# A change to a kernel

A Trainium2 kernel in raw Bass. Each change is traced through the code before it is run; then its result is given, and at the end why.

## The inputs

From the reference program:

~~~python
kernel_name = 'mk_rec_standalone_d1_rec_r8_fdf15a'
_drawn_inputs = setup_inputs
def setup_inputs(seed: int=0):
    np.random.seed(seed)
    _w = jnp.asarray
    def _rec_inputs():
        import jax
        import jax.numpy as jnp
        _rk = jax.random.key(seed)
        r_batch_idxes = jax.random.randint(jax.random.fold_in(_rk, 1), (1024,), 28, 99986, jnp.int32)
        return r_batch_idxes
    r_batch_idxes = _rec_inputs()
    def _L0_rec_setup():
        import jax, jax.numpy as jnp
        import numpy as np
        ITEM_NUMS = 12500
        EMB_DIM = 128
        HID_DIM = 128
        N_ITEMS = 6250
        N_SESS = 6250
        N_TOTAL = N_SESS + N_ITEMS
        NNZ_S = 62500
        NNZ_A = 400000
        BATCH = 256
        N_SCORE = 6250
        key = jax.random.key(seed)
        ks = jax.random.split(key, 12)
        return {'emb_table': jax.random.normal(ks[0], (ITEM_NUMS, EMB_DIM), jnp.float32), 'W': jax.random.normal(ks[1], (EMB_DIM, HID_DIM), jnp.float32) * 0.01, 'b': jax.random.normal(ks[2], (HID_DIM,), jnp.float32) * 0.01, 'sess_vals': jax.random.uniform(ks[3], (NNZ_S,), jnp.float32), 'A_vals': jax.random.uniform(ks[4], (NNZ_A,), jnp.float32), 'batch_idxes': jax.random.randint(ks[5], (BATCH,), 0, N_TOTAL), 'item_idxes': jax.random.randint(ks[6], (N_SCORE,), 0, N_TOTAL), 'item_emb_idxes': jax.random.randint(ks[7], (N_ITEMS,), 0, ITEM_NUMS), 'sess_rows': jax.random.randint(ks[8], (NNZ_S,), 0, N_SESS), 'sess_cols': jax.random.randint(ks[9], (NNZ_S,), 0, N_ITEMS), 'A_rows': jax.random.randint(ks[10], (NNZ_A,), 0, N_TOTAL), 'A_cols': jax.random.randint(ks[11], (NNZ_A,), 0, N_TOTAL)}
    _L0_rec_all = _L0_rec_setup()
    _L0_rec_in = {k: v for k, v in _L0_rec_all.items() if k in ('emb_table', 'W', 'b', 'sess_vals', 'A_vals', 'item_idxes', 'item_emb_idxes', 'sess_rows', 'sess_cols', 'A_rows', 'A_cols')}
    del _L0_rec_all
    return {'r_batch_idxes': r_batch_idxes, 'L0_rec_emb_table': _L0_rec_in['emb_table'], 'L0_rec_W': _L0_rec_in['W'], 'L0_rec_b': _L0_rec_in['b'], 'L0_rec_sess_vals': _L0_rec_in['sess_vals'], 'L0_rec_A_vals': _L0_rec_in['A_vals'], 'L0_rec_item_idxes': _L0_rec_in['item_idxes'], 'L0_rec_item_emb_idxes': _L0_rec_in['item_emb_idxes'], 'L0_rec_sess_rows': _L0_rec_in['sess_rows'], 'L0_rec_sess_cols': _L0_rec_in['sess_cols'], 'L0_rec_A_rows': _L0_rec_in['A_rows'], 'L0_rec_A_cols': _L0_rec_in['A_cols']}
def setup_inputs(seed=0):
    import zlib
    import numpy as np
    out = dict(_drawn_inputs(seed))
    spreads = {}
    factors = {}
    for name, (base, spread) in spreads.items():
        noise = np.random.default_rng([zlib.crc32(name.encode()), seed]).standard_normal(out[name].shape)
        drawn = base * np.exp(spread * noise) if base else spread * noise
        out[name] = jnp.asarray(drawn.astype(out[name].dtype))
    for name, factor in factors.items():
        out[name] = (out[name] * factor).astype(out[name].dtype)
    return out
~~~

## The kernel

This version passes the check below. Parts that the changes do not touch are left out, as marked.

~~~python
from contextlib import ExitStack
import concourse.bass as bass
from concourse import mybir
F32 = mybir.dt.float32
I32 = mybir.dt.int32
BF16 = mybir.dt.bfloat16
ALU = mybir.AluOpType
ACT = mybir.ActivationFunctionType
AX_X = mybir.AxisListType.X
P = 128
D = 128
N_SESS = 6250
# ... lines 13 to 18 left out
Q = 32
BATCH_Q = 4
NQ = Q // BATCH_Q
U = 8
FLD = 2
OWN = 8192.0
FAR = float(1 << 20)
COL_BITS = 14
class EdgeList:
    def __init__(self, name, nnz, parts, n_rows):
# ... lines 29 to 33 left out
        self.groups = -(-self.cols // Q)
        self.bins = -(-n_rows // P)
        self.nb = self.bins + 1
        slots = Q * P + U * self.bins
        self.kblocks = -(-slots // (U * P))
        self.hi = self.kblocks * U
        units = -(-(nnz + (U - 1) * self.groups * self.bins) // U) + self.bins * (P // U - 1)
# ... lines 41 to 55 stand in the diff
BT = BATCH // P
def build_program(nc, batch_idx, emb, w, bias, sess_vals, a_vals, item_idx, item_emb_idx,
                  sess_rows, sess_cols, a_rows, a_cols, out):
    with ExitStack() as ctx:
        def sb(name, shape, dt):
            return ctx.enter_context(nc.sbuf_tensor(name, shape, dt))
        def ps(name, shape, dt=F32):
            return ctx.enter_context(nc.psum_tensor(name, shape, dt))
        def sem(name):
            return ctx.enter_context(nc.semaphore(name))
# ... lines 66 to 87 stand in the diff
        iota_hi = sb("iota_hi", [P, A.hi, FLD], F32)
# ... lines 89 to 105 stand in the diff
        low_i = sb("low_i", [P, Q], I32)
        pos_lo = sb("pos_lo", [P, Q], F32)
        pos_hi = sb("pos_hi", [P, Q], F32)
        lstart = sb("lstart", [A.nb, A.groups], F32)
        size = sb("size", [A.nb, A.groups], F32)
        gscan = sb("gscan", [A.nb, A.groups], F32)
        delta = sb("delta", [A.nb, A.groups], F32)
        ddelta = sb("ddelta", [A.nb, A.groups], F32)
        tot_i = sb("tot_i", [A.nb, 1], I32)
        tot = sb("tot", [A.nb, 1], F32)
        bstart = sb("bstart", [A.nb, 1], F32)
        cend = sb("cend", [A.nb, 1], F32)
# ... lines 118 to 123 stand in the diff
        st_dest = sb("st_dest", [P, 2, A.kblocks], I32)
# ... lines 125 to 133 stand in the diff
        w_sb = sb("w_sb", [D, D], F32)
        b_sb = sb("b_sb", [D, 1], F32)
        iidx = sb("iidx", [P, 2, IT], I32)
        bidx = sb("bidx", [P, BT], I32)
        bneg = sb("bneg", [P, IT], I32)
        cnt_ps = ps("cnt_ps", [P, 512])
        col_ps = ps("col_ps", [P, 512])
        rank_ps = [ps(f"rank_ps{i}", [P, 512]) for i in range(2)]
        bin_ps = ps("bin_ps", [P, 512])
        tr_ps = ps("tr_ps", [P, 512])
        sum_ps = [ps(f"sum_ps{i}", [P, 512]) for i in range(2)]
        s_const = sem("s_const")
        s_iota = sem("s_iota")
# ... lines 147 to 149 left out
        s_raw = [sem(f"s_raw_{L.name}") for L in LISTS]
        s_raw_free = sem("s_raw_free")
        s_zero = sem("s_zero")
        s_zeroed = sem("s_zeroed")
        s_dve = sem("s_dve")
# ... lines 155 to 161 stand in the diff
            S[-1]["st_used"] = [sem(f"st_used{h}_{L.name}") for h in range(2)]
            S[-1]["gath"] = [sem(f"gath{k}_{L.name}") for k in range(NG)]
        s_fin = {k: sem("fin_" + k) for k in ("idx", "idx_ok", "w", "item_g", "batch_g", "turned", "turned_act", "turned_dve",
                                              "h", "h_read", "o", "o_read_act", "o_read_dve", "out0", "out1")}
        s_pass = {e: sem("pass_" + e) for e in ("pool", "act", "pe", "dve", "sp")}
        item_g = sums[:, 0:IT * D].rearrange("p (t f) -> p t f", f=D)
        item_flat = edges[:, 0:N_SCORE]
# ... lines 169 to 181 left out
        def _(sp):
            sp.dma_start(iidx[0:IP, 0, :], item_emb_idx.rearrange("(p t) -> p t", t=IT)).then_inc(s_idx, 16)
            sp.dma_start(iidx[0:IP, 1, :], item_idx.rearrange("(p t) -> p t", t=IT)).then_inc(s_fin["idx"], 16)
            sp.dma_start(bidx[:, :], batch_idx.rearrange("(p t) -> p t", t=BT)).then_inc(s_fin["idx"], 16)
            sp.dma_start(w_sb[:, :], w).then_inc(s_fin["w"], 16)
            sp.dma_start(b_sb[:, :], bias.rearrange("(p a) -> p a", a=1)).then_inc(s_fin["w"], 16)
            for n, L in enumerate(LISTS):
                s = S[n]
                if n:
                    sp.wait_ge(S[n - 1]["sums_out"], 32)
                for j, src in enumerate(raw_in[n]):
                    dst = raw(j, L) if j == 2 else raw(j, L).bitcast(I32)
                    sp.dma_start(dst, src.rearrange("(p t) -> p t", t=L.cols)).then_inc(s_raw[n], 16)
# ... lines 195 to 211 stand in the diff
                    sp.dma_start(x_rows[0:full * P, :].rearrange("(b p) f -> p b f", p=P),
                                 sums[:, 0:full * D].rearrange("p (b f) -> p b f", f=D)).then_inc(s["sums_out"], 16)
                    sp.dma_start(x_rows[full * P:N_SESS, :],
                                 sums[0:rest, full * D:(full + 1) * D]).then_inc(s["sums_out"], 16)
                else:
                    half = L.bins // 2
                    for a, b in ((0, half), (half, L.bins)):
# ... lines 219 to 221 left out
            for t in range(BT):
                sp.wait_ge(s_fin["o_read_act"], OA * (t + 1))
                sp.wait_ge(s_fin["o_read_dve"], OD * (t + 1))
                sp.dma_start(out_v[t], orow[t % 2]).then_inc(s_fin[("out0", "out1")[t % 2]], 16)
            for k in ("out0", "out1"):
# ... lines 227 to 233 stand in the diff
            x_stage = store[0:IP, 0:IT * D].rearrange("p (t f) -> p t f", f=D)
            for t in range(IT):
                pool.indirect_dma_start(x_stage[:, t, :], None, emb,
                                        bass.IndirectOffsetOnAxis(iidx[0:IP, 0, t:t + 1], 0)).then_inc(s_xg, 16)
            pool.wait_ge(s_xg, 16 * IT)
            pool.dma_start(x_rows[N_SESS:N_TOTAL, :].rearrange("(p t) f -> p t f", t=IT), x_stage).then_inc(s_x, 16)
            pool.dma_start(item_rows.rearrange("(p t) f -> p t f", t=IT), x_stage).then_inc(s_x, 16)
            pool.wait_ge(s_x, 32)
# ... lines 242 to 248 stand in the diff
                    for h in range(2):
                        pool.wait_ge(s["staged"], i * 2 + h + 1)
                        pool.sem_inc(s_pass["pool"], 1)
                        for k in range(L.kblocks):
                            pool.indirect_dma_start(
# ... lines 254 to 260 stand in the diff
                        for k in range(h * HALF, (h + 1) * HALF):
                            pool.indirect_dma_start(gath[:, k, :], None, item_rows if n == 0 else x_rows,
                                                    bass.IndirectOffsetOnAxis(st_col[:, k:k + 1], 0)
# ... lines 264 to 266 left out
            for t in range(IT):
                pool.indirect_dma_start(item_g[0:IP, t, :], None, h_rows,
                                        bass.IndirectOffsetOnAxis(iidx[0:IP, 1, t:t + 1], 0)).then_inc(s_fin["item_g"], 16)
            for t in range(BT):
                pool.indirect_dma_start(batch_g[:, t, :], None, h_rows,
                                        bass.IndirectOffsetOnAxis(bidx[:, t:t + 1], 0)).then_inc(s_fin["batch_g"], 16)
        @block.scalar
        def _(act):
            act.wait_ge(s_x, 32)
            for n, L in enumerate(LISTS):
                s = S[n]
                W2 = L.hi * FLD
                act.sem_inc(s["stored"], 1)
                with act.Fori(0, L.groups) as g:
                    act.wait_ge(s["placed"], g * NQ + (NQ + 2))
                    act.sem_inc(s_pass["act"], 1)
                    act.copy(store[:, bass.ds(g * W2, W2)], bin_ps[:, 0:W2]).then_inc(s["stored"], 1)
                act.wait_ge(s["stored"], L.groups + 1)
                def stage(g, h, used):
                    act.wait_ge(s["dest"], g + 1)
                    act.sem_inc(s_pass["act"], 1)
                    if used is not None:
                        act.wait_ge(s["st_used"][h], used)
                        act.sem_inc(s_pass["act"], 1)
                    act.copy(st_dest[:, h, 0:L.kblocks], dest[:, bass.ds(g * L.kblocks, L.kblocks)])
                    act.copy(st_units[:, h, 0:W2], store[:, bass.ds(g * W2, W2)]).then_inc(s["staged"], 1)
                for h in range(2):
                    stage(h, h, None)
# ... lines 295 to 301 stand in the diff
                        for h in range(2):
# ... lines 303 to 309 stand in the diff
                act.wait_ge(s_fin["turned"], t + 1)
                act.copy(item_t[:, :, t], fin_ps[t % 2][:, 0:IP]).then_inc(s_fin["turned_act"], 1)
# ... lines 312 to 330 left out
        def _(pe):
            pe.wait_ge(s_const, 1)
            for n, L in enumerate(LISTS):
# ... lines 334 to 375 stand in the diff
                    pe.wait_ge(s["chunk_cmp"], c + 1)
                    nc.tensor.matmul(rank_ps[0][0:1, :], ones[0:L.bins, :], chunk_cmp[0:L.bins, :],
                                     start=True, stop=True).then_inc(s["chunk_bin"], 1)
                with pe.Fori(0, L.groups) as g:
                    pe.wait_ge(s["reached"], g + 1)
                    pe.sem_inc(s_pass["pe"], 1)
                    for k in range(L.kblocks):
                        last = nc.tensor.matmul(cnt_ps[:, k:k + 1], reached[0:NB, k * P:(k + 1) * P],
                                                ddelta[0:NB, bass.ds(g, 1)], start=True, stop=True)
# ... lines 385 to 396 stand in the diff
                            pe.wait_ge(s["spread"], t * 2 + h + 1)
                            pe.sem_inc(s_pass["pe"], 1)
                            pe.wait_ge(s["added"], t * NG + h * HALF + 1)
                            pe.sem_inc(s_pass["pe"], 1)
                            for k in range(h * HALF, (h + 1) * HALF):
                                pe.wait_ge(s["gath"][k], (t + 1) * 16)
                                kk = k - h * HALF
                                last = nc.tensor.matmul(sum_ps[kk // 4][:, (kk % 4) * D:(kk % 4 + 1) * D],
                                                        spread[:, k, :], gath[:, k, :], start=True, stop=True)
                            last.then_inc(s["summed"], 1)
# ... lines 407 to 429 left out
            for t in range(BT):
                for c in range(NC):
                    i = t * NC + c
                    wd = min(512, N_SCORE - c * 512)
                    if i >= 4:
                        tt, cc = divmod(i - 4, NC)
                        done = (OA, OD)[cc % 2] * tt + cc // 2 + 1
                        pe.wait_ge(s_fin[("o_read_act", "o_read_dve")[cc % 2]], done)
# ... lines 438 to 440 left out
        def _(dve):
            chain = [0]
            def link(ins):
                chain[0] += 1
                ins.then_inc(s_dve, 1)
                dve.wait_ge(s_dve, chain[0])
            dve.wait_ge(s_iota, 2)
            link(dve.tensor_copy(part_f[:, :], part_i[:, :]))
            link(dve.tensor_copy(iota_f[:, :], iota_i[:, :]))
            dve.tensor_copy(iota_bf[:, :], iota_f[:, 0:P])
            for f in range(FLD):
                dve.tensor_copy(iota_hi[:, :, f], iota_f[:, 0:A.hi])
            link(dve.tensor_scalar(rank_tmp[:, :], iota_f[:, 0:P], part_f[:, :], OWN, ALU.is_equal, ALU.mult))
            link(dve.scalar_tensor_tensor(rank_mat[:, :], iota_f[:, 0:P], part_f[:, :], rank_tmp[:, :], ALU.is_gt, ALU.add))
# ... lines 455 to 468 stand in the diff
            dve.memset(base[:, :], 0.0).then_inc(s_const, 1)
            dve.wait_ge(s_fin["idx"], 32)
            for ix, wdt in ((iidx[0:IP, 1, :], IT), (bidx[:, :], BT)):
                neg = bneg[0:ix.shape[0], 0:wdt]
                link(dve.tensor_scalar(neg, ix, 0.0, float(N_TOTAL), ALU.is_lt, ALU.mult))
                link(dve.tensor_tensor(ix, ix, neg, ALU.add))
                link(dve.tensor_scalar(ix, ix, 0.0, float(N_TOTAL - 1), ALU.max, ALU.min))
            dve.sem_inc(s_fin["idx_ok"], 1)
            for n, L in enumerate(LISTS):
# ... lines 478 to 494 stand in the diff
                link(dve.tensor_copy(bins[0:L.parts, 0:L.cols], high_i))
                link(dve.tensor_scalar(high_i, rows_i, P - 1, COL_BITS, ALU.bitwise_and, ALU.logical_shift_left))
                dve.tensor_tensor(rec[0:L.parts, 0:L.cols, 0], cols_i, high_i, ALU.add)
                link(dve.tensor_copy(rec[0:L.parts, 0:L.cols, 1], vals))
# ... lines 499 to 552 stand in the diff
                link(dve.tensor_tensor_scan(gscan[0:NB, 0:G], size[0:NB, 0:G], size[0:NB, 0:G], 0.0, ALU.add, ALU.bypass))
                link(dve.tensor_scalar(tot_i[0:NB, :], gscan[0:NB, G - 1:G], float(P // U - 1), None, ALU.add))
                link(dve.tensor_scalar(tot_i[0:NB, :], tot_i[0:NB, :], 4, None, ALU.logical_shift_right))
                dve.tensor_copy(tot[0:NB, :], tot_i[0:NB, :]).then_inc(s["totals"], 1)
                dve.tensor_tensor(delta[0:NB, 0:G], gscan[0:NB, 0:G], size[0:NB, 0:G], ALU.subtract)
                dve.tensor_scalar(last_mul[0:NB, 0:1], part_f[0:NB, :], float(L.bins), None, ALU.not_equal)
                dve.tensor_scalar(last_mul[0:NB, 1:2], part_f[0:NB, :], float(L.bins), FAR, ALU.is_equal, ALU.mult)
                dve.wait_ge(s["starts"], 1)
                link(dve.tensor_scalar(bstart[0:NB, :], cnt_ps[0:NB, 0:1], float(P // U), None, ALU.mult))
                link(dve.tensor_tensor(cend[0:NB, :], cnt_ps[0:NB, 0:1], tot[0:NB, :], ALU.add))
                link(dve.scalar_tensor_tensor(delta[0:NB, 0:G], delta[0:NB, 0:G], bstart[0:NB, :], lstart[0:NB, 0:G],
                                              ALU.add, ALU.subtract))
                dve.tensor_scalar(delta[0:NB, 0:G], delta[0:NB, 0:G], last_mul[0:NB, 0:1], last_mul[0:NB, 1:2],
# ... lines 566 to 571 stand in the diff
                    link(dve.tensor_scalar(cend_c[0:NB, :], cend[0:NB, :], -float(c * 512), None, ALU.add))
                    dve.tensor_scalar(chunk_cmp[0:NB, :], iota_f[0:NB, 0:512], cend_c[0:NB, :], None,
                                      ALU.is_ge).then_inc(s["chunk_cmp"], 1)
                    dve.wait_ge(s["chunk_bin"], c + 1)
                    link(dve.tensor_copy(binrow[:, c * 512:c * 512 + wd], rank_ps[0][0:1, 0:wd]))
                with dve.Fori(0, G) as g:
                    dve.tensor_scalar(reached[0:NB, 0:L.kblocks * P], iota_f[0:NB, 0:L.kblocks * P],
                                      lstart[0:NB, bass.ds(g, 1)], None, ALU.is_ge).then_inc(s["reached"], 1)
                    dve.wait_ge(s["dest_ps"], g + 1)
# ... lines 581 to 603 stand in the diff
                            dve.wait_ge(s["summed"], t * 2 + h + 1)
# ... lines 605 to 612 stand in the diff
                            dve.sem_inc(s_pass["dve"], 1)
                            for k in range(h * HALF, (h + 1) * HALF):
                                kk = k - h * HALF
                                b = dve.value_load(binrow[0:1, bass.ds(t * NG + k, 1)], min_val=0, max_val=L.bins)
                                dst = sums[:, bass.ds(b * D, D)]
# ... lines 618 to 623 stand in the diff
                dve.wait_ge(s_fin["turned"], t + 1)
                dve.tensor_copy(item_t[:, :, t], fin_ps[t % 2][:, 0:IP]).then_inc(s_fin["turned_dve"], 1)
# ... lines 626 to 654 left out
~~~

## The check

Each version is built for the chip and then run in the instruction-level simulator with its race detector on. The run must end, and the outputs must be finite and agree with the reference within bounds. A version can fail by a data race, a semaphore race, a deadlock, NaN or inf, wrong values, a read of memory that it has not written, or a refusal by the build. The simulator fills memory that was never written with NaN and refuses most reads of bytes that still belong to an earlier tile. The race detector takes semaphore waits and drains, with what follows from them, as order. Queue order serves between TensorE's matmuls and transposes, except in the row-tile case below; on another engine it does not order a compute instruction's write after an earlier compute instruction's read, whatever the distance. It also counts as data races, when nothing orders them, two engines on one PSUM bank and 32-partition quadrant, reads included; two matmuls from different row tiles of one tiling mode into one bank and quadrant; and two Pool instructions in which different Q7 cores both read or both write the same 16 partitions, the cores being counted from each operand's start partition. A wait on an engine's compute instruction covers its earlier compute instructions. Most reads of SBUF or PSUM bytes last written under another tensor's name are refused, padding included.

## Change 1, to the kernel above

~~~diff
--- before.py
+++ after.py
@@ -41,15 +41,17 @@
         self.blocks = -(-units * U // (P * P))
         self.chunks = self.blocks * P
         self.units = self.chunks * P // U
+        assert self.groups % 2 == 0
 SESSION = EdgeList("sess", NNZ_S, 125, N_SESS)
 ADJACENCY = EdgeList("adj", NNZ_A, 128, N_TOTAL)
 LISTS = (SESSION, ADJACENCY)
 HALF = 8
-CHAIN = 8
+CHAIN = 11
 UB = P * P // U
 NC = -(-N_SCORE // 512)
 NBC = BATCH // 512
 OA, OD = -(-NC // 2), NC // 2
+IOTA = ADJACENCY.kblocks * P
 NG = 2 * HALF
 TURNS = P // NG
 IP, IT = 125, 50
@@ -66,22 +68,23 @@
         x_rows = nc.dram_tensor("x_rows", (N_TOTAL, D), F32, kind="Internal").ap()
         item_rows = nc.dram_tensor("item_rows", (N_ITEMS, D), F32, kind="Internal").ap()
         h_rows = nc.dram_tensor("h_rows", (ADJACENCY.bins * P, D), F32, kind="Internal").ap()
-        records = [nc.dram_tensor(f"rec_{L.name}", (L.units, U * FLD), F32, kind="Internal").ap()
+        records = [nc.dram_tensor(f"rec_{L.name}", (L.units + UB, U * FLD), F32, kind="Internal").ap()
                    for L in LISTS]
         A = ADJACENCY
-        COLS = A.groups * Q
+        COLS = (A.groups + 1) * Q
         sums = sb("sums", [P, max(A.nb * D, IT * D + N_SCORE)], F32)
         edges = sb("edges", [P, COLS * FLD + COLS], F32)
         fields = edges[:, 0:COLS * FLD]
         bin_of = edges[:, COLS * FLD:]
         store = sb("store", [P, A.groups * A.hi * FLD], F32)
         zeros = sb("zeros", [P, 512], F32)
-        onehot_bin = sb("onehot_bin", [P, Q * A.nb], BF16)
+        turns_i = sb("turns_i", [1, 2], I32)
+        onehot_bin = sb("onehot_bin", [P, 2, Q * A.nb], BF16)
         NSLOT = 8
         onehot_lo = sb("onehot_lo", [P, NSLOT * P], F32)
-        placed = sb("placed", [P, NSLOT, A.hi * FLD], F32)
-        iota_i = sb("iota_i", [P, 1024], I32)
-        iota_f = sb("iota_f", [P, 1024], F32)
+        placed = sb("placed", [P, NSLOT, P], F32)
+        iota_i = sb("iota_i", [P, IOTA], I32)
+        iota_f = sb("iota_f", [P, IOTA], F32)
         part_i = sb("part_i", [P, 1], I32)
         part_f = sb("part_f", [P, 1], F32)
         iota_bf = sb("iota_bf", [P, P], BF16)
@@ -89,17 +92,20 @@
         rank_mat = sb("rank_mat", [P, P], BF16)
         rank_tmp = sb("rank_tmp", [P, P], F32)
         step = sb("step", [P, 96], BF16)
-        sel = sb("sel", [64, Q, P], F32)
+        sel = sb("sel", [P, Q, P], BF16)
         sel_base = sb("sel_base", [64, 1], F32)
         ident = sb("ident", [P, P], F32)
         before = sb("before", [P, P], F32)
         diff = sb("diff", [P, P], F32)
         ones = sb("ones", [P, 1], F32)
+        round_up = sb("round_up", [1, 1], F32)
         unit_no = sb("unit_no", [P, A.kblocks], F32)
         cnt_i = sb("cnt_i", [64, A.nb], I32)
         cnt8 = sb("cnt8", [64, A.nb], F32)
         incl = sb("incl", [64, A.nb], F32)
         base = sb("base", [64, A.nb], F32)
+        base_i = sb("base_i", [64, 2, A.nb], I32)
+        base_hl = sb("base_hl", [P, A.nb], BF16)
         pos_f = sb("pos_f", [P, Q], F32)
         pos_i = sb("pos_i", [P, Q], I32)
         tmp_i = sb("tmp_i", [P, Q], I32)
@@ -118,6 +124,7 @@
         last_mul = sb("last_mul", [A.nb, 2], F32)
         reached = sb("reached", [A.nb, A.kblocks * P], F32)
         chunk_cmp = sb("chunk_cmp", [A.nb, 512], F32)
+        ends_i = sb("ends_i", [1, 1], I32)
         cend_c = sb("cend_c", [A.nb, 1], F32)
         dest = sb("dest", [P, A.groups * A.kblocks], I32)
         st_units = sb("st_units", [P, 2, A.hi * FLD], F32)
@@ -125,9 +132,9 @@
         rec_in = sb("rec_in", [P, P * FLD], F32)
         rc_i = sb("rc_i", [P, P], I32)
         rlo_i = sb("rlo_i", [P, P], I32)
-        col_i = sb("col_i", [P, P], I32)
-        rlo_f = sb("rlo_f", [P, P], F32)
-        val_f = sb("val_f", [P, P], F32)
+        col_i = sb("col_i", [P, 2 * P], I32)
+        rlo_f = sb("rlo_f", [P, 2 * P], F32)
+        val_f = sb("val_f", [P, 2 * P], F32)
         st_col = sb("st_col", [P, NG], I32)
         gath = sb("gath", [P, NG, D], F32)
         spread = sb("spread", [P, NG, P], F32)
@@ -155,7 +162,7 @@
         S = []
         for L in LISTS:
             S.append({k: sem(f"{k}_{L.name}") for k in (
-                "onehot", "counted", "base", "ranks", "ranks_read", "places", "placed", "binned", "stored", "chain", "meta_chain",
+                "onehot", "counted", "base", "ranks", "ranks_read", "places", "placed", "binned", "stored", "chain", "meta_chain", "blocks", "done",
                 "columns", "totals", "starts", "delta", "ddelta", "chunk_cmp", "chunk_bin", "binrow",
                 "reached", "dest_ps", "dest", "staged", "rec_in", "transposed", "meta", "meta_used",
                 "st_col", "spread", "summed", "added", "sums_out")})
@@ -195,17 +202,19 @@
                 if n == 0:
                     sp.wait_ge(s_zero, 1)
                     for m, M in enumerate(LISTS):
-                        for z in range(0, M.blocks, 2):
-                            nch = min(2, M.blocks - z)
+                        for z in range(0, M.blocks + 1, 2):
+                            nch = min(2, M.blocks + 1 - z)
                             sp.dma_start(records[m][z * UB:(z + nch) * UB, :].rearrange("(p a) f -> p (a f)", p=P),
                                          zeros[:, 0:nch * P * FLD]).then_inc(s_zeroed, 16)
                 for h in range(2):
                     sp.wait_ge(s["st_used"][h], 16 * L.kblocks * (L.groups // 2))
                 rec_v = records[n].rearrange("(c u) f -> c (u f)", u=P // U)
-                with sp.Fori(0, L.blocks) as blk:
+                sp.wait_ge(s["blocks"], 1)
+                used = sp.value_load(turns_i[0:1, n:n + 1], min_val=1, max_val=L.blocks)
+                with sp.Fori(0, used + 1) as blk:
                     sp.wait_ge(s["transposed"], blk + 1)
                     sp.dma_start(rec_in[:, :], rec_v[bass.ds(blk * P, P), :]).then_inc(s["rec_in"], 16)
-                sp.wait_ge(s["added"], L.chunks + 1)
+                sp.wait_ge(s["done"], 1)
                 if n == 0:
                     full = N_SESS // P
                     rest = N_SESS - full * P
@@ -227,7 +236,7 @@
                 sp.wait_ge(s_fin[k], 16 * (BT // 2))
         @block.gpsimd
         def _(pool):
-            pool.iota(iota_i[:, :], pattern=[[1, 1024]], base=0, channel_multiplier=0).then_inc(s_iota, 1)
+            pool.iota(iota_i[:, :], pattern=[[1, IOTA]], base=0, channel_multiplier=0).then_inc(s_iota, 1)
             pool.iota(part_i[:, :], pattern=[[1, 1]], base=0, channel_multiplier=1).then_inc(s_iota, 1)
             pool.memset(zeros[:, :], 0.0).then_inc(s_zero, 1)
             pool.wait_ge(s_idx, 16)
@@ -242,7 +251,7 @@
             for n, L in enumerate(LISTS):
                 s = S[n]
                 if n == 0:
-                    pool.wait_ge(s_zeroed, 16 * sum(-(-M.blocks // 2) for M in LISTS))
+                    pool.wait_ge(s_zeroed, 16 * sum(-(-(M.blocks + 1) // 2) for M in LISTS))
                 else:
                     pool.wait_ge(S[0]["sums_out"], 32)
                 with pool.Fori(0, L.groups // 2) as i:
@@ -254,7 +263,9 @@
                                 records[n][:, :], bass.IndirectOffsetOnAxis(st_dest[:, h, k:k + 1], 0),
                                 st_units[:, h, k * U * FLD:(k + 1) * U * FLD], None,
                                 bounds_check=L.units - 1, oob_is_err=False).then_inc(s["st_used"][h], 16)
-                with pool.Fori(0, L.chunks // NG) as i:
+                pool.wait_ge(s["blocks"], 1)
+                used = pool.value_load(turns_i[0:1, n:n + 1], min_val=1, max_val=L.blocks)
+                with pool.Fori(0, used * TURNS) as i:
                     for h in range(2):
                         pool.wait_ge(s["st_col"], i * 2 + h + 1)
                         pool.sem_inc(s_pass["pool"], 1)
@@ -295,7 +306,9 @@
                 with act.Fori(1, L.groups // 2) as i:
                     for h in range(2):
                         stage(i * 2 + h, h, i * (16 * L.kblocks))
-                with act.Fori(0, L.blocks) as blk:
+                act.wait_ge(s["blocks"], 1)
+                used = act.value_load(turns_i[0:1, n:n + 1], min_val=1, max_val=L.blocks)
+                with act.Fori(0, used) as blk:
                     act.wait_ge(s["meta"], blk + 1)
                     act.sem_inc(s_pass["act"], 1)
                     with act.Fori(0, TURNS) as i:
@@ -303,7 +316,7 @@
                             act.wait_ge(s["summed"], (blk * TURNS + i) * 2 + h + 1)
                             act.sem_inc(s_pass["act"], 1)
                             act.copy(st_col[:, h * HALF:(h + 1) * HALF],
-                                     col_i[:, bass.ds(i * NG + h * HALF, HALF)]).then_inc(s["st_col"], 1)
+                                     col_i[:, bass.ds((blk & 1) * P + i * NG + h * HALF, HALF)]).then_inc(s["st_col"], 1)
                     act.wait_ge(s["st_col"], (blk + 1) * (2 * TURNS))
                     act.sem_inc(s["meta_used"], 1)
             for t in range(0, IT, 2):
@@ -334,42 +347,53 @@
                 s = S[n]
                 NB = L.nb
                 W2 = L.hi * FLD
-                with pe.Fori(0, L.groups) as g:
-                    for q in range(NQ):
-                        pe.wait_ge(s["onehot"], g * NQ + (q + 1))
-                        for c in range(q * BATCH_Q, (q + 1) * BATCH_Q):
+                def count(g, par):
+                    for q in range(NQ // 2):
+                        pe.wait_ge(s["onehot"], g * (NQ // 2) + (q + 1))
+                        for c in range(q * 2 * BATCH_Q, (q + 1) * 2 * BATCH_Q):
                             last = nc.tensor.matmul(cnt_ps[0:64, 0:NB], step[:, Q - 1 - c:Q - 1 - c + 64],
-                                                    onehot_bin[:, c * NB:(c + 1) * NB],
+                                                    onehot_bin[:, par, c * NB:(c + 1) * NB],
                                                     start=(c == 0), stop=(c == Q - 1))
                     last.then_inc(s["counted"], 1)
-                    pe.wait_ge(s["base"], g + 1)
+                def ranks(g, par, q):
+                    pe.wait_ge(s["ranks_read"], g * NQ + (q + 1))
                     pe.sem_inc(s_pass["pe"], 1)
-                    nc.tensor.matmul(col_ps[0:A.nb, bass.ds(g, 1)], base[:, :], sel_base[:, :], start=True, stop=True)
-                    nc.tensor.matmul(col_ps[0:A.nb, bass.ds(g + 128, 1)], cnt8[:, :], sel_base[:, :],
-                                     start=True, stop=True).then_inc(s["columns"], 1)
-                    for q in range(NQ):
-                        pe.wait_ge(s["ranks_read"], g * NQ + (q + 1))
+                    bank = rank_ps[q % 2]
+                    nc.tensor.matmul(bank[:, 0:BATCH_Q * NB], rank_mat[:, :],
+                                     onehot_bin[:, par, q * BATCH_Q * NB:(q + 1) * BATCH_Q * NB],
+                                     start=True, stop=False)
+                    for c in range(BATCH_Q):
+                        last = nc.tensor.matmul(bank[:, c * NB:(c + 1) * NB], sel[:, q * BATCH_Q + c, :],
+                                                base_hl[:, 0:NB], start=False, stop=(c == BATCH_Q - 1))
+                    last.then_inc(s["ranks"], 1)
+                count(0, 0)
+                with pe.Fori(0, L.groups // 2) as i:
+                    for par in range(2):
+                        g = i * 2 + par
+                        pe.wait_ge(s["base"], g + 1)
                         pe.sem_inc(s_pass["pe"], 1)
-                        bank = rank_ps[q % 2]
-                        nc.tensor.matmul(bank[:, 0:BATCH_Q * NB], rank_mat[:, :],
-                                         onehot_bin[:, q * BATCH_Q * NB:(q + 1) * BATCH_Q * NB],
-                                         start=True, stop=False)
-                        for c in range(BATCH_Q):
-                            last = nc.tensor.matmul(bank[:, c * NB:(c + 1) * NB], sel[:, q * BATCH_Q + c, :],
-                                                    base[:, 0:NB], start=False, stop=(c == BATCH_Q - 1))
-                        last.then_inc(s["ranks"], 1)
-                    pe.wait_ge(s["stored"], g + 1)
-                    pe.sem_inc(s_pass["pe"], 1)
-                    for q in range(NQ):
-                        pe.wait_ge(s["places"], g * NQ + (q + 1))
+                        nc.tensor.matmul(col_ps[0:A.nb, bass.ds(g, 1)], base[:, :], sel_base[:, :], start=True, stop=True)
+                        nc.tensor.matmul(col_ps[0:A.nb, bass.ds(g + 128, 1)], cnt8[:, :], sel_base[:, :],
+                                         start=True, stop=True).then_inc(s["columns"], 1)
+                        ranks(g, par, 0)
+                        ranks(g, par, 1)
+                        count(g + 1, 1 - par)
+                        for q in range(2, NQ):
+                            ranks(g, par, q)
+                        pe.wait_ge(s["stored"], g + 1)
                         pe.sem_inc(s_pass["pe"], 1)
-                        for c in range(q * BATCH_Q, (q + 1) * BATCH_Q):
-                            last = nc.tensor.matmul(bin_ps[:, 0:W2], onehot_lo[:, (c % NSLOT) * P:(c % NSLOT + 1) * P],
-                                                    placed[:, c % NSLOT, 0:W2], start=(c == 0), stop=(c == Q - 1))
-                        last.then_inc(s["placed"], 1)
+                        for q in range(NQ):
+                            pe.wait_ge(s["places"], g * NQ + (q + 1))
+                            pe.sem_inc(s_pass["pe"], 1)
+                            for c in range(q * BATCH_Q, (q + 1) * BATCH_Q):
+                                last = nc.tensor.matmul(bin_ps[:, 0:P], onehot_lo[:, (c % NSLOT) * P:(c % NSLOT + 1) * P],
+                                                        placed[:, c % NSLOT, :], start=(c == 0), stop=(c == Q - 1))
+                            last.then_inc(s["placed"], 1)
                 pe.wait_ge(s["totals"], 1)
                 nc.tensor.matmul(cnt_ps[0:NB, 0:1], before[0:NB, 0:NB], tot[0:NB, :], start=True, stop=True).then_inc(s["starts"], 1)
                 pe.wait_ge(s["delta"], 1)
+                nc.tensor.matmul(cnt_ps[0:1, 127:128], tot[0:NB, :], ones[0:NB, :], start=True, stop=False)
+                nc.tensor.matmul(cnt_ps[0:1, 127:128], ones[0:1, :], round_up[0:1, :], start=False, stop=True)
                 nc.tensor.matmul(cnt_ps[0:NB, 128:128 + L.groups], diff[0:NB, 0:NB], delta[0:NB, 0:L.groups],
                                  start=True, stop=True).then_inc(s["starts"], 1)
                 for c in range(L.chunks // 512 + (L.chunks % 512 > 0)):
@@ -385,12 +409,19 @@
                     last.then_inc(s["dest_ps"], 1)
                 pe.sem_inc(s["transposed"], 1)
                 pe.sem_inc(s["summed"], 2)
-                with pe.Fori(0, L.blocks) as blk:
-                    pe.wait_ge(s["rec_in"], (blk + 1) * 16)
+                rec_v = rec_in[:, :].rearrange("c (e f) -> c e f", f=FLD)
+                def turn_records(number):
+                    pe.wait_ge(s["rec_in"], number * 16)
                     pe.sem_inc(s_pass["pe"], 1)
-                    rec_v = rec_in[:, :].rearrange("c (e f) -> c e f", f=FLD)
                     nc.tensor.transpose(tr_ps[:, 0:P], rec_v[:, :, 0], ident[:, :])
                     nc.tensor.transpose(tr_ps[:, P:2 * P], rec_v[:, :, 1], ident[:, :]).then_inc(s["transposed"], 1)
+                pe.wait_ge(s["blocks"], 1)
+                used = pe.value_load(turns_i[0:1, n:n + 1], min_val=1, max_val=L.blocks)
+                turn_records(1)
+                with pe.Fori(0, used) as blk:
+                    pe.wait_ge(s["meta"], blk + 1)
+                    pe.sem_inc(s_pass["pe"], 1)
+                    turn_records(blk + 2)
                     with pe.Fori(0, TURNS) as i:
                         for h in range(2):
                             t = blk * TURNS + i
@@ -455,14 +486,18 @@
             dve.tensor_scalar(ident[:, :], iota_f[:, 0:P], part_f[:, :], None, ALU.is_equal)
             dve.tensor_scalar(before[:, :], iota_f[:, 0:P], part_f[:, :], None, ALU.is_gt)
             link(dve.tensor_scalar(rank_tmp[:, :], iota_f[:, 0:P], -1.0, part_f[:, :], ALU.add, ALU.is_equal))
-            dve.scalar_tensor_tensor(diff[:, :], iota_f[:, 0:P], part_f[:, :], rank_tmp[:, :], ALU.is_equal, ALU.subtract)
+            link(dve.scalar_tensor_tensor(diff[:, :], iota_f[:, 0:P], part_f[:, :], rank_tmp[:, :], ALU.is_equal, ALU.subtract))
             dve.tensor_scalar(step[:, :], iota_f[:, 0:96], float(Q), None, ALU.is_ge)
-            dve.tensor_scalar(sel_base[:, :], part_f[0:64, :], float(Q), None, ALU.is_equal)
-            link(dve.memset(sel[:, :, :], 1.0))
+            link(dve.tensor_scalar(rank_tmp[:, 0:1], part_f[:, :], 64.0, -64.0, ALU.is_ge, ALU.mult))
+            link(dve.tensor_tensor(rank_tmp[:, 1:2], part_f[:, :], rank_tmp[:, 0:1], ALU.add))
+            link(dve.tensor_scalar(rank_tmp[:, 2:3], rank_tmp[:, 1:2], float(Q), None, ALU.is_equal))
+            dve.tensor_copy(sel_base[:, :], rank_tmp[0:64, 2:3])
             link(dve.tensor_scalar(sel[:, :, :].rearrange("k c m -> k m c"),
-                                   iota_f[0:64, 0:Q].rearrange("k (a c) -> k a c", a=1).broadcast_to([64, P, Q]),
-                                   part_f[0:64, :], sel_base[:, :], ALU.is_equal, ALU.add))
+                                   iota_f[:, 0:Q].rearrange("k (a c) -> k a c", a=1).broadcast_to([P, P, Q]),
+                                   rank_tmp[:, 1:2], rank_tmp[:, 2:3], ALU.is_equal, ALU.add))
+            dve.memset(placed[:, :, :], 0.0)
             dve.memset(ones[:, :], 1.0)
+            dve.memset(round_up[:, :], float(P - 1))
             for k in range(A.kblocks):
                 dve.tensor_scalar(unit_no[:, k:k + 1], part_f[:, :], float(k * P), None, ALU.add)
             dve.memset(cnt8[:, :], 0.0)
@@ -478,17 +513,13 @@
                 s = S[n]
                 NB = L.nb
                 G = L.groups
-                W = G * Q
+                W = (G + 1) * Q
                 W2 = L.hi * FLD
                 rows_i, cols_i, vals = raw(0, L).bitcast(I32), raw(1, L).bitcast(I32), raw(2, L)
                 high_i = raw(3, L).bitcast(I32)
                 dve.wait_ge(s_raw[n], 48)
-                if n == 0:
-                    dve.memset(edges[:, W * FLD:W * FLD + W], -1.0)
-                    link(dve.memset(edges[:, 0:W * FLD], 0.0))
-                else:
-                    dve.memset(edges[:, W * FLD:W * FLD + W], -1.0)
-                    link(dve.memset(edges[:, 0:W * FLD], 0.0))
+                dve.memset(edges[:, W * FLD:W * FLD + W], -1.0)
+                link(dve.memset(edges[:, 0:W * FLD], 0.0))
                 rec = edges[:, 0:W * FLD].rearrange("p (t f) -> p t f", f=FLD)
                 bins = edges[:, W * FLD:W * FLD + W]
                 link(dve.tensor_scalar(high_i, rows_i, 7, None, ALU.logical_shift_right))
@@ -499,54 +530,66 @@
                 link(dve.memset(sums[:, 0:NB * D], 0.0))
                 dve.sem_inc(s["ranks_read"], 2)
                 dve.sem_inc(s["placed"], 2)
-                with dve.Fori(0, G) as g:
-                    c0 = g * Q
-                    for c in range(Q):
-                        last = dve.tensor_scalar(onehot_bin[:, c * NB:(c + 1) * NB], iota_bf[:, 0:NB],
-                                                 bins[:, bass.ds(c0 + c, 1)], None, ALU.is_equal)
-                        if c % BATCH_Q == BATCH_Q - 1:
-                            last.then_inc(s["onehot"], 1)
-                    dve.wait_ge(s["counted"], g + 1)
-                    step_no = [0]
-                    def linked(ins):
-                        step_no[0] += 1
-                        ins.then_inc(s["chain"], 1)
-                        dve.wait_ge(s["chain"], g * CHAIN + step_no[0])
-                    dve.tensor_copy(base[0:32, 0:NB], cnt_ps[0:32, 0:NB])
-                    linked(dve.tensor_scalar(cnt_i[32:64, 0:NB], cnt_ps[32:64, 0:NB], float(U - 1), None, ALU.add))
-                    linked(dve.tensor_scalar(cnt_i[32:64, 0:NB], cnt_i[32:64, 0:NB], 3, 3,
-                                             ALU.logical_shift_right, ALU.logical_shift_left))
-                    linked(dve.tensor_copy(cnt8[32:64, 0:NB], cnt_i[32:64, 0:NB]))
-                    linked(dve.tensor_tensor_scan(incl[32:64, 0:NB], cnt8[32:64, 0:NB], cnt8[32:64, 0:NB], 0.0,
-                                                  ALU.add, ALU.bypass))
-                    dve.tensor_tensor(base[32:64, 0:NB], incl[32:64, 0:NB], cnt8[32:64, 0:NB],
-                                      ALU.subtract).then_inc(s["base"], 1)
-                    for q in range(NQ):
-                        dve.wait_ge(s["ranks"], g * NQ + (q + 1))
-                        last = dve.tensor_reduce(pos_f[:, q * BATCH_Q:(q + 1) * BATCH_Q],
-                                                 rank_ps[q % 2][:, 0:BATCH_Q * NB].rearrange("p (c b) -> p c b", b=NB),
-                                                 AX_X, ALU.max)
-                        last.then_inc(s["ranks_read"], 1)
-                    dve.wait_ge(s["ranks_read"], g * NQ + (NQ + 2))
-                    linked(dve.tensor_scalar(pos_i[:, :], pos_f[:, :], -OWN, None, ALU.add))
-                    dve.tensor_scalar(low_i[:, :], pos_i[:, :], 3, P - 1, ALU.arith_shift_right, ALU.bitwise_and)
-                    linked(dve.tensor_scalar(tmp_i[:, :], pos_i[:, :], 10, 3, ALU.arith_shift_right, ALU.logical_shift_left))
-                    linked(dve.tensor_scalar(pos_i[:, :], pos_i[:, :], U - 1, None, ALU.bitwise_and))
-                    dve.tensor_copy(pos_lo[:, :], low_i[:, :])
-                    linked(dve.tensor_tensor(pos_hi[:, :], tmp_i[:, :], pos_i[:, :], ALU.add))
-                    assert step_no[0] == CHAIN
-                    for c in range(Q):
-                        k = c % NSLOT
-                        if c % BATCH_Q == 0:
-                            dve.wait_ge(s["placed"], g * NQ + (c // BATCH_Q + 1))
-                        dve.tensor_scalar(onehot_lo[:, k * P:(k + 1) * P], iota_f[:, 0:P], pos_lo[:, c:c + 1], None,
-                                          ALU.is_equal)
-                        last = dve.scalar_tensor_tensor(
-                            placed[:, k, 0:W2].rearrange("p (h f) -> p h f", f=FLD), iota_hi[:, 0:L.hi, :],
-                            pos_hi[:, c:c + 1],
-                            rec[:, bass.ds(c0 + c, 1), :].broadcast_to([P, L.hi, FLD]), ALU.is_equal, ALU.mult)
-                        if c % BATCH_Q == BATCH_Q - 1:
-                            last.then_inc(s["places"], 1)
+                def onehots(g, par):
+                    oh = onehot_bin[:, par, 0:Q * NB].rearrange("p (c b) -> p c b", b=NB)
+                    for q in range(NQ // 2):
+                        c = q * 2 * BATCH_Q
+                        dve.tensor_tensor(
+                            oh[:, c:c + 2 * BATCH_Q, :],
+                            iota_bf[:, 0:NB].rearrange("p (a b) -> p a b", a=1).broadcast_to([P, 2 * BATCH_Q, NB]),
+                            bins[:, bass.ds(g * Q + c, 2 * BATCH_Q)].rearrange("p (c a) -> p c a", a=1).broadcast_to(
+                                [P, 2 * BATCH_Q, NB]), ALU.is_equal).then_inc(s["onehot"], 1)
+                onehots(0, 0)
+                with dve.Fori(0, G // 2) as i:
+                    for par in range(2):
+                        g = i * 2 + par
+                        step_no = [0]
+                        def linked(ins):
+                            step_no[0] += 1
+                            ins.then_inc(s["chain"], 1)
+                            dve.wait_ge(s["chain"], g * CHAIN + step_no[0])
+                        dve.wait_ge(s["counted"], g + 1)
+                        dve.tensor_copy(base[0:32, 0:NB], cnt_ps[0:32, 0:NB])
+                        linked(dve.tensor_scalar(cnt_i[32:64, 0:NB], cnt_ps[32:64, 0:NB], float(U - 1), None, ALU.add))
+                        linked(dve.tensor_scalar(cnt_i[32:64, 0:NB], cnt_i[32:64, 0:NB], 3, 3,
+                                                 ALU.logical_shift_right, ALU.logical_shift_left))
+                        linked(dve.tensor_copy(cnt8[32:64, 0:NB], cnt_i[32:64, 0:NB]))
+                        linked(dve.tensor_tensor_scan(incl[32:64, 0:NB], cnt8[32:64, 0:NB], cnt8[32:64, 0:NB], 0.0,
+                                                      ALU.add, ALU.bypass))
+                        linked(dve.tensor_tensor(base[32:64, 0:NB], incl[32:64, 0:NB], cnt8[32:64, 0:NB], ALU.subtract))
+                        linked(dve.tensor_copy(base_i[:, 0, 0:NB], base[:, 0:NB]))
+                        dve.tensor_scalar(base_i[:, 1, 0:NB], base_i[:, 0, 0:NB], 8, 8,
+                                          ALU.logical_shift_right, ALU.logical_shift_left)
+                        linked(dve.tensor_scalar(base_i[:, 0, 0:NB], base_i[:, 0, 0:NB], 255, None, ALU.bitwise_and))
+                        dve.tensor_copy(base_hl[0:64, 0:NB], base_i[:, 1, 0:NB])
+                        dve.tensor_copy(base_hl[64:128, 0:NB], base_i[:, 0, 0:NB]).then_inc(s["base"], 1)
+                        onehots(g + 1, 1 - par)
+                        for q in range(NQ):
+                            dve.wait_ge(s["ranks"], g * NQ + (q + 1))
+                            dve.tensor_reduce(pos_f[:, q * BATCH_Q:(q + 1) * BATCH_Q],
+                                              rank_ps[q % 2][:, 0:BATCH_Q * NB].rearrange("p (c b) -> p c b", b=NB),
+                                              AX_X, ALU.max).then_inc(s["ranks_read"], 1)
+                        dve.wait_ge(s["ranks_read"], g * NQ + (NQ + 2))
+                        linked(dve.tensor_scalar(pos_i[:, :], pos_f[:, :], -OWN, None, ALU.add))
+                        dve.tensor_scalar(low_i[:, :], pos_i[:, :], 3, P - 1, ALU.arith_shift_right, ALU.bitwise_and)
+                        linked(dve.tensor_scalar(tmp_i[:, :], pos_i[:, :], 10, 3,
+                                                 ALU.arith_shift_right, ALU.logical_shift_left))
+                        linked(dve.tensor_scalar(pos_i[:, :], pos_i[:, :], U - 1, None, ALU.bitwise_and))
+                        dve.tensor_copy(pos_lo[:, :], low_i[:, :])
+                        linked(dve.tensor_tensor(pos_hi[:, :], tmp_i[:, :], pos_i[:, :], ALU.add))
+                        assert step_no[0] == CHAIN
+                        for c in range(Q):
+                            k = c % NSLOT
+                            if c % BATCH_Q == 0:
+                                dve.wait_ge(s["placed"], g * NQ + (c // BATCH_Q + 1))
+                            dve.tensor_scalar(onehot_lo[:, k * P:(k + 1) * P], iota_f[:, 0:P], pos_lo[:, c:c + 1], None,
+                                              ALU.is_equal)
+                            last = dve.scalar_tensor_tensor(
+                                placed[:, k, 0:W2].rearrange("p (h f) -> p h f", f=FLD), iota_hi[:, 0:L.hi, :],
+                                pos_hi[:, c:c + 1],
+                                rec[:, bass.ds(g * Q + c, 1), :].broadcast_to([P, L.hi, FLD]), ALU.is_equal, ALU.mult)
+                            if c % BATCH_Q == BATCH_Q - 1:
+                                last.then_inc(s["places"], 1)
                 dve.wait_ge(s["columns"], G)
                 dve.tensor_scalar(lstart[0:NB, 0:G], col_ps[0:NB, 0:G], 1.0 / U, None, ALU.mult)
                 link(dve.tensor_scalar(size[0:NB, 0:G], col_ps[0:NB, 128:128 + G], 1.0 / U, None, ALU.mult))
@@ -566,6 +609,10 @@
                                   ALU.mult, ALU.add).then_inc(s["delta"], 1)
                 dve.wait_ge(s["starts"], 2)
                 link(dve.tensor_copy(ddelta[0:NB, 0:G], cnt_ps[0:NB, 128:128 + G]))
+                link(dve.tensor_copy(ends_i[0:1, 0:1], cnt_ps[0:1, 127:128]))
+                link(dve.tensor_scalar(ends_i[0:1, 0:1], ends_i[0:1, 0:1], 7, None, ALU.logical_shift_right))
+                link(dve.tensor_scalar(turns_i[0:1, n:n + 1], ends_i[0:1, 0:1], 1.0, None, ALU.max))
+                dve.sem_inc(s["blocks"], 1)
                 binrow = edges[0:1, 0:L.chunks].bitcast(I32)
                 for c in range(-(-L.chunks // 512)):
                     wd = min(512, L.chunks - c * 512)
@@ -581,23 +628,28 @@
                     dve.sem_inc(s_pass["dve"], 1)
                     dve.tensor_tensor(dest[:, bass.ds(g * L.kblocks, L.kblocks)], cnt_ps[:, 0:L.kblocks],
                                       unit_no[:, 0:L.kblocks], ALU.add).then_inc(s["dest"], 1)
-                dve.sem_inc(s["meta_used"], 1)
+                dve.sem_inc(s["meta_used"], 2)
                 dve.sem_inc(s["added"], 1)
-                with dve.Fori(0, L.blocks) as blk:
-                    dve.wait_ge(s["transposed"], blk + 2)
+                def take_apart(number, par):
+                    dve.wait_ge(s["transposed"], number + 1)
+                    dve.sem_inc(s_pass["dve"], 1)
+                    dve.wait_ge(s["meta_used"], number)
+                    dve.sem_inc(s_pass["dve"], 1)
                     dve.tensor_copy(rc_i[:, :], tr_ps[:, 0:P]).then_inc(s["meta_chain"], 1)
-                    dve.tensor_copy(val_f[:, :], tr_ps[:, P:2 * P])
-                    dve.wait_ge(s["meta_used"], blk + 1)
-                    dve.sem_inc(s_pass["dve"], 1)
-                    dve.wait_ge(s["meta_chain"], blk * 3 + 1)
+                    dve.tensor_copy(val_f[:, bass.ds(par * P, P)], tr_ps[:, P:2 * P])
+                    dve.wait_ge(s["meta_chain"], number * 3 - 2)
                     dve.tensor_scalar(rlo_i[:, :], rc_i[:, :], COL_BITS, None,
                                       ALU.logical_shift_right).then_inc(s["meta_chain"], 1)
-                    dve.tensor_scalar(col_i[:, :], rc_i[:, :], (1 << COL_BITS) - 1, None,
+                    dve.tensor_scalar(col_i[:, bass.ds(par * P, P)], rc_i[:, :], (1 << COL_BITS) - 1, None,
                                       ALU.bitwise_and).then_inc(s["meta"], 1)
-                    dve.wait_ge(s["meta_chain"], blk * 3 + 2)
-                    dve.tensor_copy(rlo_f[:, :], rlo_i[:, :]).then_inc(s["meta_chain"], 1)
-                    dve.wait_ge(s["meta_chain"], blk * 3 + 3)
+                    dve.wait_ge(s["meta_chain"], number * 3 - 1)
+                    dve.tensor_copy(rlo_f[:, bass.ds(par * P, P)], rlo_i[:, :]).then_inc(s["meta_chain"], 1)
+                    dve.wait_ge(s["meta_chain"], number * 3)
                     dve.sem_inc(s_pass["dve"], 1)
+                used = dve.value_load(turns_i[0:1, n:n + 1], min_val=1, max_val=L.blocks)
+                take_apart(1, 0)
+                with dve.Fori(0, used) as blk:
+                    take_apart(blk + 2, (blk + 1) & 1)
                     with dve.Fori(0, TURNS) as i:
                         t = blk * TURNS + i
                         for h in range(2):
@@ -605,8 +657,8 @@
                             dve.sem_inc(s_pass["dve"], 1)
                             for k in range(h * HALF, (h + 1) * HALF):
                                 last = dve.tensor_scalar(spread[:, k, :], iota_f[:, 0:P],
-                                                         rlo_f[:, bass.ds(i * NG + k, 1)],
-                                                         val_f[:, bass.ds(i * NG + k, 1)], ALU.is_equal, ALU.mult)
+                                                         rlo_f[:, bass.ds((blk & 1) * P + i * NG + k, 1)],
+                                                         val_f[:, bass.ds((blk & 1) * P + i * NG + k, 1)], ALU.is_equal, ALU.mult)
                             last.then_inc(s["spread"], 1)
                         for h in range(2):
                             dve.wait_ge(s["summed"], t * 2 + h + 3)
@@ -618,6 +670,8 @@
                                 dve.wait_ge(s["added"], t * NG + (k + 1))
                                 dve.tensor_tensor(dst, dst, sum_ps[kk // 4][:, (kk % 4) * D:(kk % 4 + 1) * D],
                                                   ALU.add).then_inc(s["added"], 1)
+                dve.wait_ge(s["added"], used * P + 1)
+                dve.sem_inc(s["done"], 1)
                 if n == 0:
                     dve.wait_ge(S[0]["sums_out"], 32)
             for t in range(1, IT, 2):
~~~

### Trace

1. The hunks in order.
   - Constants: `CHAIN` 8 to 11, `IOTA`, and an assert that groups is even.
   - Buffers: `records` gains `UB` rows, `COLS` gains one group, and `onehot_bin` is doubled. `placed` becomes P wide, iota shrinks, and `sel` becomes BF16 on 128 partitions. `round_up`, `base_i`, `base_hl`, `ends_i` and `turns_i` are new. `col_i`, `rlo_f` and `val_f` are doubled.
   - Semaphores `blocks` and `done` are new.
   - SP, Pool, ACT, PE and DVE take the block loop count from `turns_i`. SP loads one block more.
   - PE: the count of group g+1 moves inside group g, rank matmuls use `base_hl`, bin matmuls are 128 wide, and records are transposed one block ahead.
   - DVE setup: a new `sel` and a `placed` memset.
   - DVE group loop: batched `onehots`, and the base split into high and low parts; DVE block loop: a `take_apart` that runs ahead.

2. Sizes. SESSION has 500 columns, 16 groups, 49 bins and nb 50. Its slots are 4096+392, so kblocks is 5 and hi 40. Its units bound is 9234, so blocks is 5. ADJACENCY has 3125 columns, 98 groups, 98 bins, nb 99, kblocks 5, hi 40 and blocks 30. Both group counts are even, so the assert holds. `IOTA` is 640, which covers the largest printed iota reads, `0:L.kblocks * P` and `0:512`. Per partition, `onehot_bin` grows 6336 bytes, `placed` 1536, `edges` 384, the three doubled buffers 1536, and `base_i` with `base_hl` 990. `sel` gives back 8192 and the two iotas 3072. The net is a slight shrink, so space closes.

3. Do extra rows and columns stay inside their buffers? Zeroing runs `M.blocks + 1` blocks: 31 for ADJACENCY, in pieces of at most 2, ending at row 31*2048, which is `units + UB`. The source is at most 512 columns of `zeros`. SP's last block index is `used` ≤ 30, so it reads rows that were zeroed. `onehots(G, ...)` reads bins at G*Q to G*Q+31, and W is (G+1)*Q, with that tail memset to -1. Both close.

4. One-hot buffers and the count. `onehots(g + 1, 1 - par)` overwrites the half last read by ranks of g-1. DVE has waited for `ranks` up to g*NQ before that, so those matmuls are done. PE's `count(g + 1, ...)` writes `cnt_ps` after waiting for `onehot`, at (g+1)*4+1 and on. Those increments are later on DVE than the reads of `cnt_ps` for group g, so they cover them. DVE increments 4 per group and PE waits for 4 per group. The first trip uses `count(0, 0)` and `onehots(0, 0)`. The last makes a count of G that nothing reads, and PE's later `cnt_ps` writes follow it in TensorE order. This closes.

5. Rank arithmetic. `rank_tmp[:, 1:2]` is the partition modulo 64. `sel` is one where that equals c or equals 32, on both halves. `base_hl[0:64]` holds multiples of 256 and `base_hl[64:128]` the low 8 bits. With bases up to about 4880, both parts are exact in BF16. The product therefore equals the old FP32 `base` product, so no wrong value arises here.

6. Chain count. The linked instructions in a group are cnt_i, its shift, cnt8, the scan, base, the base_i copy and the masked base_i, which makes 7. Then come pos_i, tmp_i, pos_i again and pos_hi, which makes 11, equal to `CHAIN`. The waits `g * CHAIN + step_no[0]` therefore match in group 0 (1 to 11) and group 1 (12 to 22).

7. Neighbours among the added DVE instructions:
   `linked(dve.tensor_copy(base_i[:, 0, 0:NB], base[:, 0:NB]))`, which waits for 6 in group 0;
   `dve.tensor_scalar(base_i[:, 1, 0:NB], base_i[:, 0, 0:NB], 8, 8, ...)`, with no increment and no wait;
   `linked(dve.tensor_scalar(base_i[:, 0, 0:NB], base_i[:, 0, 0:NB], 255, None, ALU.bitwise_and))`.
   The second reads plane 0. The third writes plane 0 in place, on the same 64 partitions and NB columns. Does anything order that write after that read? The wait at chain 6 stands before the read, and the wait at 7 comes after the write has been issued. No drain, semaphore or other engine lies between. The check says queue order on an engine other than TensorE does not order a write after an earlier read, at any distance. The pair is therefore unordered in group 0 of the SESSION list, and in every later group. The third instruction's own read of plane 0 is within one instruction and is no issue.

8. Is there a cover elsewhere, as in the similar `pos_i` sequence? There `low_i` reads `pos_i` unlinked, but the linked `tmp_i` instruction follows, and its wait covers the `low_i` read before `pos_i` is overwritten. The setup hunk likewise wraps the `diff` instruction in `link`, because `rank_tmp` is overwritten after it. The base split has no instruction of that sort between the read and the write. The Trainium skill's VectorE page describes a flush that keeps the next op from starting early, yet it says a next op that is not held can start earlier, and that the drain is no data-visibility fence. So it supplies no order the detector would credit. The suspicion stands.

9. Remaining places, block loop. `turn_records(blk + 2)` waits for `meta` blk+1, whose increment follows both DVE reads of `tr_ps`. SP's overwrite of `rec_in` waits for `transposed`. `meta_used` starts at 2, so `take_apart(1)` and `take_apart(2)` pass, and number 3 needs ACT to finish block 0. ACT can do that, because its `st_col` waits need only `summed` of block 0. The half of `val_f` rewritten by number 3 was read by `spread` in block 0, and DVE's `summed` waits cover those reads. No cycle appears.

10. Loop counts. `tot` summed plus 127, shifted by 7, gives blocks rounded up, at least 1. `turns_i` is complete before `blocks` is raised, as each step is linked. `done` follows the wait for `added` at used*P+1, and 16 additions times 8 turns give 128 per block plus the initial 1. This closes.

11. `placed` columns 80 to 127 come from the setup memset and are never rewritten, so the 128-wide matmul adds zeros. `base_hl` is rewritten in the next group only after all `ranks` waits of this one. Both close.

12. Weighing: the counts, sizes and cross-engine handshakes hold. The one fault is the in-place mask of `base_i[:, 0, 0:NB]` straight behind an unwaited read of the same bytes. It does not depend on data or timing, and it is met in the first group of the first list. The results would likely be right in value, so the forecast is a report by the race detector.

Verdict before the run: it fails with a data race (chance of passing: 14 in 100).

### Result

The version passed the check.

## Why change 1 passed

A near version failed with a data race:

~~~text
RaceCondition: Single-core race (core 0)
WRITE(rank_tmp) without proper synchronization with prior op READ(rank_tmp) which is DVE instruction #11, but this WRITE is only synchronized with DVE instructions through #10.
Prior Instruction I-2731 : DVE TensorScalarPtr wait:S[s_dve]>=5 out=[dt.float32@diff_set:[[128, 128], [1, 128]]] in=[dt.float32@iota_f_set:[[640, 128], [1, 128]], dt.float32@part_f_set:[[1, 128], [1, 1]], dt.float32@rank_tmp_set:[[128, 128], [1, 128]]] op0=AluOpType.is_equal reverse0=False op1=AluOpType.subtract reverse1=False apply_transpose=False is_tensor_scalar_addr=False is_scalar_tensor_tensor=True is_tensor_tensor_scan=False negate_second_output=False 
[cut]
~~~

From that version to this one:

~~~diff
--- before.py
+++ after.py
@@ -487,5 +487,5 @@
             dve.tensor_scalar(before[:, :], iota_f[:, 0:P], part_f[:, :], None, ALU.is_gt)
             link(dve.tensor_scalar(rank_tmp[:, :], iota_f[:, 0:P], -1.0, part_f[:, :], ALU.add, ALU.is_equal))
-            dve.scalar_tensor_tensor(diff[:, :], iota_f[:, 0:P], part_f[:, :], rank_tmp[:, :], ALU.is_equal, ALU.subtract)
+            link(dve.scalar_tensor_tensor(diff[:, :], iota_f[:, 0:P], part_f[:, :], rank_tmp[:, :], ALU.is_equal, ALU.subtract))
             dve.tensor_scalar(step[:, :], iota_f[:, 0:96], float(Q), None, ALU.is_ge)
             link(dve.tensor_scalar(rank_tmp[:, 0:1], part_f[:, :], 64.0, -64.0, ALU.is_ge, ALU.mult))
~~~

The fragile place shown by a run is the reuse of `rank_tmp` in the DVE setup. `diff` reads all of it, and soon after `rank_tmp[:, 0:1]` is written by an instruction that reads only `part_f`. In the near version `diff` had no increment and no wait of its own. Counting the printed DVE setup instructions from `part_f`, `diff` is #11 and the `rank_tmp` write before it is #10. These are the message's numbers, and its `s_dve>=5` is that write's `link`. The later write's own line is cut off, but the code leaves only `rank_tmp[:, 0:1]`: it is the first write of `rank_tmp` after `diff`, and its `link` covers `diff` for every later one. Here `link(...)` puts an increment on `diff` and a DVE wait behind it, so the read is finished before the write. The rule is the check's: queue order outside TensorE does not order a write after an earlier read.

The `base_i` split looks alike but was not reported. Its mask instruction reads exactly the bytes it overwrites, whereas the reported write reads only `part_f`. A likely reading is that the detector then holds the in-place instruction's own read as the latest one on that engine. Neither the message nor a skill page states this. The pass settles nothing about that pair on the chip.

The other handshakes close by their counts, such as `CHAIN` at 11.

The trace in hindsight. Step 7 went wrong, and steps 8 and 12 built on it. It called the `base_i[:, 0, 0:NB]` mask unordered behind the plane-0 read and set aside that the mask is in place: "The third instruction's own read of plane 0 is within one instruction and is no issue." It assumed that an in-place write is judged against the earlier read exactly as a pure write is; the run did not report this pair, which speaks against that. The printed line shows the same slice as input and output, which should have lowered the certainty, although the stated rule alone gives no exemption. What step 12 called "the one fault" was not reported.

Step 8 did see that `diff` was wrapped because `rank_tmp` is overwritten, but used it only as a contrast and never closed it as the real risk. The sizes, the 11 chain steps, the semaphore trips and the block counts recount correctly.

To carry over. When a DVE scratch tile is reused, check that a wait covers its last reader before an instruction that only writes it, as `link` on `diff` does. An instruction that masks the same slice in place may be judged differently by the detector: this run did not report one.
